# A change to a kernel

A Trainium2 kernel in Tile for eight cores. Each change is traced through the code before it is run; then its result is given, and at the end why.

## The inputs

From the reference program:

~~~python
kernel_name = 'mk_perceiver_d1_seqx_r4_9c0083'
~~~

The reference program's inputs, by name, type and shape, before any split over the cores:

~~~text
x: bfloat16 [2, 256, 256]
ctx_1024: bfloat16 [2, 4096, 256]
L0_xattn_w_q: bfloat16 [256, 1024]
L0_xattn_w_k: bfloat16 [256, 1024]
L0_xattn_w_v: bfloat16 [256, 1024]
L0_xattn_w_o: bfloat16 [1024, 256]
L0_attn_Wq: bfloat16 [256, 1024]
L0_attn_Wkv: bfloat16 [256, 2048]
L0_attn_Wo: bfloat16 [1024, 256]
L0_attn_pre_proj: bfloat16 [16, 16]
L0_attn_post_proj: bfloat16 [16, 16]
L0_attn_mem_k: bfloat16 [16, 16, 64]
L0_attn_mem_v: bfloat16 [16, 16, 64]
L0_ffn_w_gate: bfloat16 [768, 256]
L0_ffn_w_up: bfloat16 [768, 256]
L0_ffn_w_down: bfloat16 [256, 768]
~~~

## The kernel

This version passes the check below.

~~~python
from concourse import bass, mybir
from concourse.libnrt import (
    PhysicalAddress,
    get_dma_mask_from_physical,
    logical_to_physical_core_id,
)
BF = mybir.dt.bfloat16
F32 = mybir.dt.float32
I16 = mybir.dt.int16
U16 = mybir.dt.uint16
ALU = mybir.AluOpType
ACTF = mybir.ActivationFunctionType
AX = mybir.AxisListType
POOL = mybir.EngineType.Pool
ALL8 = [list(range(8))]
QMAX = 32767.0
SAFE = 60.0
def input_shard_spec():
    grp = ("core_b", "hbm")
    all8 = ("core_a", "core_b", "hbm")
    return {
        "x": ("core_a", None, None),
        "ctx_1024": ("core_a", "hbm", None),
        "L0_xattn_w_q": (None, grp),
        "L0_xattn_w_k": (None, grp),
        "L0_xattn_w_v": (None, grp),
        "L0_ffn_w_gate": (all8, None),
        "L0_ffn_w_up": (all8, None),
        "L0_ffn_w_down": (all8, None),
    }
def _peers(arm):
    me = arm.logical % 8
    base = arm.logical - me
    out = []
    for r in range(8):
        phys = logical_to_physical_core_id(base + r, arm.node_id_4, trn_type="TRN2")
        out.append((r, phys, PhysicalAddress.from_phys(phys)))
    return me, int(arm) % 128, out
def _engine_sets(src, peers, wanted):
    legal = {r: get_dma_mask_from_physical(src, phys) for r, phys, _ in peers if r in wanted}
    far = [r for r in wanted if legal[r] != 0xFFFF]
    near = [r for r in wanted if legal[r] == 0xFFFF]
    masks, taken = {}, 0
    if far:
        per = max(1, 8 // max(len(far), 1)) if near else 8 // len(far)
        pool = [e for e in range(16) if legal[far[0]] >> e & 1]
        for k, r in enumerate(far):
            m = sum(1 << e for e in pool[k * per : (k + 1) * per])
            masks[r] = m
            taken |= m
    if near:
        pool = [e for e in range(16) if not taken >> e & 1]
        per = len(pool) // len(near)
        for k, r in enumerate(near):
            masks[r] = sum(1 << e for e in pool[k * per : (k + 1) * per])
    return masks
def _transfer(mask, src, dst, pa, sem):
    return bass.RemoteDMATransfer(
        dma_engine_mask=mask,
        srcs=[src],
        dsts=[bass.Dst(dst, rid=pa.rid, pnc=pa.pnc, write_sem=sem)],
    )
def kernel(tc, ins, outs):
    nc = tc.nc
    out = outs[0]
    x = ins["x"]
    ctx = ins["ctx_1024"]
    V, S, T, G, SP = nc.vector, nc.scalar, nc.tensor, nc.gpsimd, nc.sync
    r_v = V.partition_id() % 4
    r_sp = SP.partition_id() % 4
    with tc.sbuf_pool(name="main", bufs=1) as mp:
        ctxn = mp.tile([128, 16, 256], BF, name="ctxn")
        cv = ctx[0].rearrange("(p c) d -> p c d", c=16)
        xt = mp.tile([128, 2, 256], BF, name="xt")
        wq = mp.tile([128, 2, 256], BF, name="wq")
        wk = mp.tile([128, 2, 256], BF, name="wk")
        wv = mp.tile([128, 2, 256], BF, name="wv")
        SP.dma_start(out=xt[:], in_=x[0].rearrange("(c p) d -> p c d", p=128))
        S.dma_start(out=ctxn[:, 0:4, :], in_=cv[:, 0:4, :])
        SP.dma_start(out=wk[:], in_=ins["L0_xattn_w_k"][:, :].rearrange("(c p) n -> p c n", p=128))
        S.dma_start(out=ctxn[:, 4:8, :], in_=cv[:, 4:8, :])
        SP.dma_start(out=wq[:], in_=ins["L0_xattn_w_q"][:, :].rearrange("(c p) n -> p c n", p=128))
        SP.dma_start(out=ctxn[:, 8:12, :], in_=cv[:, 8:12, :])
        SP.dma_start(out=ctxn[:, 12:16, :], in_=cv[:, 12:16, :])
        SP.dma_start(out=wv[:], in_=ins["L0_xattn_w_v"][:, :].rearrange("(c p) n -> p c n", p=128))
        wgu = mp.tile([96, 2, 256], BF, name="wgu")
        SP.dma_start(out=wgu[:, 0, :], in_=ins["L0_ffn_w_gate"][:, :])
        SP.dma_start(out=wgu[:, 1, :], in_=ins["L0_ffn_w_up"][:, :])
        wdn = mp.tile([32, 768], BF, name="wdn")
        SP.dma_start(out=wdn[:], in_=ins["L0_ffn_w_down"][:, :])
        idb = mp.tile([128, 128], BF, name="idb")
        G.memset(idb[:], 0.0)
        G.affine_select(out=idb[:], in_=idb[:], compare_op=ALU.not_equal, fill=1.0, base=0,
                        pattern=[[-1, 128]], channel_multiplier=1)
        mhalf = mp.tile([128, 2], F32, name="mhalf")
        G.memset(mhalf[:], -0.5)
        pid4 = mp.tile([128, 4], F32, name="pid4")
        pid1 = mp.tile([128, 1], F32, name="pid1")
        G.memset(pid4[:], 0.0)
        V.tensor_copy(pid1[:], pid4[:, bass.ds(r_v, 1)])
        warm = mp.tile([128, 2], F32, name="warm")
        S.activation(warm[:], mhalf[:], ACTF.Exp)
        VA = mp.tile([128, 32, 4, 65], BF, name="VA")
        ctxT = mp.tile([128, 4, 2, 512], BF, name="ctxT")
        ctxR = [mp.tile([128, 2, 2, 512], BF, name=f"ctxR{h}") for h in range(2)]
        def layernorm(src, dst, tag):
            p, n = src[0].shape[0], len(src)
            st = mp.tile([p, n, 6], F32, name=f"st{tag}")
            mv = mp.tile([p, n, 2], F32, name=f"mv{tag}")
            ve = mp.tile([p, n], F32, name=f"ve{tag}")
            rs = mp.tile([p, n], F32, name=f"rs{tag}")
            for k in range(n):
                V.bn_stats(out=st[:, k, :], in_=src[k])
                V.bn_aggr(out=mv[:, k, :], in_=st[:, k, :])
            V.tensor_scalar(ve[:], mv[:, :, 1], 1e-5, None, ALU.add)
            G.tensor_tensor(rs[:], ve[:], mhalf[0:p, 0:n], ALU.pow)
            def apply(k):
                V.tensor_scalar(dst[k], src[k], mv[:, k, 0:1], rs[:, k : k + 1], ALU.subtract, ALU.mult)
            return apply
        KT = mp.tile([128, 2, 4096], BF, name="KT")
        qT = mp.tile([128, 2, 256], BF, name="qT")
        xn = mp.tile([128, 2, 256], BF, name="xn")
        xnT = mp.tile([128, 2, 256], BF, name="xnT")
        on = mp.tile([128, 2, 4, 64], BF, name="on")
        oT = [mp.tile([128, 2, 128], BF, name=f"oT{t}") for t in range(2)]
        wTg = mp.tile([128, 4, 96], BF, name="wTg")
        wTd = mp.tile([128, 6, 32], BF, name="wTd")
        oT_all = [mp.tile([128, 4, 2, 128], BF, name=f"oT_all{t}") for t in range(2)]
        wt_all_gu = mp.tile([128, 4, 8, 96], BF, name="wt_all_gu")
        wt_all_d = mp.tile([128, 8, 6, 32], BF, name="wt_all_d")
        mx_all = mp.tile([4, 8], F32, name="mx_all")
        mh_all = mp.tile([1, 8], F32, name="mh_all")
        yall = mp.tile([64, 8, 256], BF, name="yall")
        sg = mp.tile([96, 2, 8], F32, name="sg")
        rg = mp.tile([96, 2, 8], F32, name="rg")
        tg = mp.tile([96, 2, 8, 32], F32, name="tg")
        qg = mp.tile([96, 2, 8, 32], I16, name="qg")
        dg = mp.tile([96, 2, 8, 32], BF, name="dg")
        sd = mp.tile([32, 24], F32, name="sd")
        rd = mp.tile([32, 24], F32, name="rd")
        td = mp.tile([32, 24, 32], F32, name="td")
        qd = mp.tile([32, 24, 32], I16, name="qd")
        dd = mp.tile([32, 24, 32], BF, name="dd")
        wgv = wgu[:].rearrange("p t (b e) -> p t b e", e=32)
        wdv0 = wdn[:].rearrange("p (b e) -> p b e", e=32)
        sgb, rgb = (t[:].unsqueeze(3).broadcast_to([96, 2, 8, 32]) for t in (sg, rg))
        sdb, rdb = (t[:].unsqueeze(2).broadcast_to([32, 24, 32]) for t in (sd, rd))
        deq = [
            lambda: V.tensor_reduce(sg[:], wgv, AX.X, ALU.max, apply_absolute_value=True),
            lambda: V.tensor_reduce(sd[:], wdv0, AX.X, ALU.max, apply_absolute_value=True),
            lambda: (V.tensor_scalar(sg[:], sg[:], 1.0 / 7.0, 1e-12, ALU.mult, ALU.max),
                     V.tensor_scalar(sd[:], sd[:], 1.0 / 7.0, 1e-12, ALU.mult, ALU.max),
                     V.reciprocal(rg[:], sg[:]), V.reciprocal(rd[:], sd[:])),
            lambda: G.tensor_tensor(tg[:], wgv, rgb, ALU.mult),
            lambda: G.tensor_tensor(td[:], wdv0, rdb, ALU.mult),
            lambda: V.tensor_scalar(qg[:], tg[:], 7.0, -8.0, ALU.min, ALU.max),
            lambda: V.tensor_scalar(qd[:], td[:], 7.0, -8.0, ALU.min, ALU.max),
            lambda: V.tensor_tensor(dg[:], qg[:], sgb, ALU.mult),
            lambda: V.tensor_tensor(dd[:], qd[:], sdb, ALU.mult),
        ]
        wo = mp.tile([128, 8, 256], BF, name="wo")
        aWq = mp.tile([128, 2, 1024], BF, name="aWq")
        aWkv = mp.tile([128, 2, 2048], BF, name="aWkv")
        aWo = mp.tile([128, 8, 256], BF, name="aWo")
        preE = mp.tile([128, 16], BF, name="preE")
        postE = mp.tile([128, 16], BF, name="postE")
        memk = mp.tile([16, 16, 64], BF, name="memk")
        memv = mp.tile([128, 16, 64], BF, name="memv")
        xown = mp.tile([64, 256], BF, name="xown")
        idf = mp.tile([128, 128], F32, name="idf")
        KT2 = mp.tile([128, 8, 272], BF, name="KT2")
        V2 = mp.tile([96, 3, 1024], BF, name="V2")
        xT2 = mp.tile([128, 2, 272], BF, name="xT2")
        Qbd = mp.tile([128, 8, 8, 4, 8], BF, name="Qbd")
        Pm = mp.tile([128, 8, 288], BF, name="Pm")
        m8 = mp.tile([128, 8], F32, name="m8")
        BDpre = mp.tile([128, 16, 8], BF, name="BDpre")
        BDpost = mp.tile([128, 16, 8], BF, name="BDpost")
        m8s = mp.tile([128, 8], F32, name="m8s")
        i4 = mp.tile([128, 8], F32, name="i4")
        c4 = mp.tile([128, 8], F32, name="c4")
        q4 = mp.tile([128, 1], F32, name="q4")
        tpos = mp.tile([128, 35], F32, name="tpos")
        cm = mp.tile([128, 35], BF, name="cm")
        cmask = mp.tile([128, 32], BF, name="cmask")
        gate = []
        late = mybir.DependencyInfo(mybir.DependencyClass.Sync, mybir.DependencyReason.DATA)
        def late_pool():
            G.memset(memv[:], 0.0)
            G.tensor_copy(idf[:], idb[:])
            G.memset(yall[:], 0.0)
            G.memset(xT2[:, :, 0:16], 0.0)
            G.memset(Qbd[:], 0.0)
            G.memset(Pm[:], 0.0)
            G.iota(i4[:], pattern=[[4, 8]], base=0, channel_multiplier=0, allow_small_or_imprecise_dtypes=True)
            G.iota(tpos[:], pattern=[[1, 35]], base=-3, channel_multiplier=0, allow_small_or_imprecise_dtypes=True)
        def late_dma(**kw):
            tc.add_manual_dep(SP.dma_start(**kw).ins, gate[3].ins.name, late, reason="behind the ctx exchange")
        def late_loads():
            late_dma(out=wo[:], in_=ins["L0_xattn_w_o"][:, :].rearrange("(c p) n -> p c n", p=128))
            late_dma(out=aWq[:], in_=ins["L0_attn_Wq"][:, :].rearrange("(c p) n -> p c n", p=128))
            late_dma(out=aWkv[:], in_=ins["L0_attn_Wkv"][:, :].rearrange("(c p) n -> p c n", p=128))
            late_dma(out=aWo[:], in_=ins["L0_attn_Wo"][:, :].rearrange("(c p) n -> p c n", p=128))
            pre, post = ins["L0_attn_pre_proj"], ins["L0_attn_post_proj"]
            for src, dst in ((pre, preE), (post, postE)):
                late_dma(out=dst[:], in_=src[:, :].unsqueeze(1).broadcast_to([16, 8, 16]))
            late_dma(out=memk[:], in_=ins["L0_attn_mem_k"][:, :, :].rearrange("h m d -> m h d"))
            late_dma(out=memv[0:16, :, :], in_=ins["L0_attn_mem_v"][:, :, :].rearrange("h m d -> m h d"))
            late_dma(
                out=xown[:],
                in_=x[0].rearrange("(i r) d -> r i d", r=4)[bass.ds(r_sp, 1), :, :].rearrange("o i d -> (o i) d"),
            )
        def late_constants():
            V.tensor_reduce(m8[:], idf[:].rearrange("p (h i) -> p i h", i=8), AX.X, ALU.add)
            V.tensor_scalar(m8s[:], m8[:], 0.125, None, ALU.mult)
            m8sb = m8s[:].unsqueeze(1).broadcast_to([128, 16, 8])
            m8b = m8[:].unsqueeze(1).broadcast_to([128, 16, 8])
            G.tensor_tensor(BDpre[:], preE[:].unsqueeze(2).broadcast_to([128, 16, 8]), m8sb, ALU.mult)
            G.tensor_tensor(BDpost[:], postE[:].unsqueeze(2).broadcast_to([128, 16, 8]), m8b, ALU.mult)
            V.tensor_tensor(c4[:], i4[:], m8[:], ALU.mult)
            V.tensor_reduce(q4[:], c4[:], AX.X, ALU.add)
        def late_constants2(bank):
            V.tensor_scalar(cm[:], tpos[:], q4[:], -1e30, ALU.is_gt, ALU.mult)
            V.tensor_copy(cmask[:], cm[:, bass.ds(3 - r_v, 32)])
            mk = bank.tile([128, 8, 16], BF, name="pj", tag="pj")
            for c in range(8):
                T.transpose(mk[:, c, :], memk[:, 2 * c : 2 * c + 2, :], idb[0:16, 0:16])
            V.tensor_copy(KT2[:, :, 0:16], mk[:])
        with (
            tc.psum_pool(name="ps_sc", bufs=2) as psc,
            tc.psum_pool(name="ps_acc", bufs=1) as pacc,
            tc.psum_pool(name="ps_pj", bufs=2) as ppj,
            tc.sbuf_pool(name="ptp", bufs=4) as ptp,
        ):
            kmx = mp.tile([128, 24], F32, name="kmx")
            kjunk = mp.tile([128, 2, 512], BF, name="kjunk")
            kbd = mp.tile([128, 2], BF, name="kbd")
            qabs = mp.tile([128, 2, 256], BF, name="qabs")
            okc = mp.tile([128, 1], F32, name="okc")
            okj = mp.tile([128, 8], F32, name="okj")
            one1 = mp.tile([128, 1], F32, name="one1")
            flag = mp.tile([1, 1], mybir.dt.int32, name="flag")
            def bound_keys():
                G.memset(kbd[:], 0.0)
                for hf in range(2):
                    sl = slice(64 * hf, 64 * hf + 64)
                    V.tensor_reduce(kbd[sl, hf : hf + 1], kmx[sl, :], AX.X, ALU.max, apply_absolute_value=True)
            def bound_check():
                bd = ppj.tile([128, 8], F32, name="pj", tag="pj")
                for q in range(2):
                    for pr in range(2):
                        o = 4 * q + 2 * pr
                        T.matmul(bd[:, o : o + 2], lhsT=qabs[:, pr, 128 * q : 128 * q + 128], rhs=kbd[:],
                                 start=True, stop=True, skip_group_check=True)
                V.tensor_scalar(okj[:], bd[:], 8.0 * SAFE, None, ALU.is_le, ALU.add, accum_out=okc[:])
            def bound_flag():
                tot = ppj.tile([1, 1], F32, name="pj", tag="pj")
                T.matmul(tot[:], lhsT=okc[:], rhs=one1[:], start=True, stop=True)
                V.tensor_scalar(flag[:], tot[:], 1023.5, None, ALU.is_lt)
            def exact_softmax():
                ks = mp.tile([128, 4096], BF, name="ks")
                vs = mp.tile([128, 32, 65], BF, name="vs")
                qs = mp.tile([128, 128], BF, name="qs")
                ax = mp.tile([128, 8, 65], F32, name="ax")
                mj = mp.tile([128, 4], F32, name="mj")
                nm = mp.tile([128, 1], F32, name="nm")
                hm = mp.tile([128, 2], F32, name="hm")
                G.memset(hm[:], 0.0)
                for hf in range(2):
                    G.memset(hm[64 * hf : 64 * hf + 64, hf : hf + 1], 1.0)
                def score_block(j):
                    sc = psc.tile([128, 1024], F32, name="sc", tag="sc")
                    for b in range(2):
                        T.matmul(sc[:, 512 * b : 512 * b + 512], lhsT=qs[:],
                                 rhs=ks[:, 1024 * j + 512 * b : 1024 * j + 512 * b + 512],
                                 start=True, stop=True, skip_group_check=True)
                    return sc
                with tc.For_i(0, 8) as i:
                    pr, pq = i // 4, i // 2
                    hf = i % 2
                    V.tensor_scalar(qs[:], qT[:].rearrange("p a (q n) -> p (a q) n", q=2)[:, bass.ds(pq, 1), :]
                                    .rearrange("p o n -> p (o n)"), hm[:, bass.ds(hf, 1)], None, ALU.mult)
                    V.tensor_copy(ks[:], KT[:, bass.ds(pr, 1), :].rearrange("p o n -> p (o n)"))
                    V.tensor_copy(vs[:], VA[:, :, bass.ds(pr * 2 + hf, 1), :].rearrange("p c o e -> p c (o e)"))
                    pa = ppj.tile([128, 65], F32, name="pj", tag="pj")
                    for j in range(4):
                        V.tensor_reduce(mj[:, j : j + 1], score_block(j)[:], AX.X, ALU.max)
                    V.tensor_reduce(nm[:], mj[:], AX.X, ALU.max)
                    V.tensor_scalar(nm[:], nm[:], -0.125, None, ALU.mult)
                    for j in range(4):
                        sc = score_block(j)
                        pe = ptp.tile([128, 1024], BF, name="pt", tag="pt")
                        S.activation(pe[:], sc[:], ACTF.Exp, bias=nm[:], scale=0.125)
                        tp = ppj.tile([128, 1024], BF, name="pj", tag="pj")
                        for c in range(8):
                            T.transpose(tp[:, 128 * c : 128 * c + 128], pe[:, 128 * c : 128 * c + 128], idb[:])
                        pt = ptp.tile([128, 1024], BF, name="pt", tag="pt")
                        V.tensor_copy(pt[:], tp[:])
                        for c in range(8):
                            T.matmul(pa[:], lhsT=pt[:, 128 * c : 128 * c + 128], rhs=vs[:, 8 * j + c, :],
                                     start=(j == 0 and c == 0), stop=(j == 3 and c == 7))
                    V.tensor_copy(ax[:, bass.ds(i, 1), :].rearrange("p o n -> p (o n)"), pa[:])
                for q in range(2):
                    for pr in range(2):
                        V.tensor_copy(acc[q][:, 2 * pr : 2 * pr + 2, :], ax[:, 4 * pr + 2 * q : 4 * pr + 2 * q + 2, :])
            def unit_src(u):
                h, o = u // 2, u % 2
                t = ctxT[:, h, :, :] if h < 4 else ctxR[(h - 4) // 2][:, h % 2, :, :]
                return lambda k, a, n: t[:, k, 256 * o + a : 256 * o + a + n]
            def k_proj(u):
                src = unit_src(u)
                kp = ppj.tile([128, 2, 256], F32, name="pj", tag="pj")
                for pr in range(2):
                    for k in range(2):
                        T.matmul(kp[:, pr, :], lhsT=wk[:, k, 128 * pr : 128 * pr + 128], rhs=src(k, 0, 256),
                                 start=k == 0, stop=k == 1)
                gate.append(V.tensor_scalar(KT[:, :, 256 * u : 256 * u + 256], kp[:], 1.0, None, ALU.mult, ALU.max,
                                            accum_out=kmx[:, u : u + 1]))
            def key_min(u):
                if u % 2:
                    V.tensor_scalar(kjunk[:], KT[:, :, 256 * u - 256 : 256 * u + 256], 1.0, None, ALU.mult, ALU.min,
                                    accum_out=kmx[:, 16 + u // 2 : 17 + u // 2])
            def v_proj(u, evac):
                src = unit_src(u)
                vp = ppj.tile([128, 2, 4, 64], F32, name="pj", tag="pj")
                for c in range(2):
                    for k in range(2):
                        T.matmul(vp[:, c, :, :], lhsT=src(k, 128 * c, 128), rhs=wv[:, k, :], start=k == 0, stop=k == 1)
                evac(VA[:, 2 * u : 2 * u + 2, :, 0:64], vp[:])
            acc = [pacc.tile([128, 4, 65], F32, name=f"acc{q}") for q in range(2)]
            pts = {}
            def scores(ch):
                sc = psc.tile([128, 2, 2, 256], F32, name="sc", tag="sc")
                for pr in range(2):
                    for hf in range(2):
                        T.matmul(sc[:, hf, pr, :],
                                 lhsT=KT[64 * hf : 64 * hf + 64, pr, 128 * ch : 128 * ch + 128],
                                 rhs=qT[64 * hf : 64 * hf + 64, pr, :], start=True, stop=True,
                                 skip_group_check=True)
                pt = ptp.tile([128, 2, 2, 256], BF, name="pt", tag="pt")
                S.activation(pt[:], sc[:], ACTF.Exp, scale=0.125)
                pts[ch] = pt
            def pv(ch, qs=(0, 1)):
                pt = pts[ch]
                for q in qs:
                    for pr in range(2):
                        for hf in range(2):
                            h = 2 * pr + hf
                            T.matmul(acc[q][:, h, :], lhsT=pt[:, hf, pr, 128 * q : 128 * q + 128], rhs=VA[:, ch, h, :],
                                     start=(ch == 0 and h == 0), stop=(ch == 31), skip_group_check=True)
            def ctx_transpose(h, tp):
                for c in range(4):
                    for k in range(2):
                        T.transpose(tp[:, k, 128 * c : 128 * c + 128],
                                    ctxn[:, 4 * h + c, 128 * k : 128 * k + 128], idb[:])
            sched = {mybir.EngineType.PE, mybir.EngineType.DVE, mybir.EngineType.Activation}
            with tc.manual_schedule(engines=sched):
                xn_apply = layernorm([xt[:, k, :] for k in range(2)], [xn[:, k, :] for k in range(2)], "x")
                tq = psc.tile([128, 2, 2, 512], BF, name="sc", tag="sc")
                ctx_transpose(0, tq[:, 0, :, :])
                S.copy(ctxT[:, 0, :, :], tq[:, 0, :, :])
                xn_apply(0)
                xn_apply(1)
                tp = ppj.tile([128, 2, 256], BF, name="pj", tag="pj")
                for t in range(2):
                    for k in range(2):
                        T.transpose(tp[:, k, 128 * t : 128 * t + 128], xn[:, t, 128 * k : 128 * k + 128], idb[:])
                V.tensor_copy(xnT[:], tp[:])
                k_proj(0)
                qp = ppj.tile([128, 2, 256], F32, name="pj", tag="pj")
                for pr in range(2):
                    for k in range(2):
                        T.matmul(qp[:, pr, :], lhsT=wq[:, k, 128 * pr : 128 * pr + 128], rhs=xnT[:, k, :],
                                 start=k == 0, stop=k == 1)
                S.copy(qT[:], qp[:])
                ctx_transpose(1, tq[:, 1, :, :])
                V.tensor_copy(ctxT[:, 1, :, :], tq[:, 1, :, :])
                k_proj(1)
            def keep_warm(dst, n):
                for _ in range(n):
                    T.matmul(dst, lhsT=idb[:, 0 : dst.shape[0]], rhs=KT[:, 0, 0:512], start=True, stop=True,
                             skip_group_check=True)
            def unit(u):
                scores(2 * u)
                if u >= 14:
                    pv(2 * u - 2)
                scores(2 * u + 1)
                if u == 15:
                    bound_flag()
                if u < 2:
                    tp = ppj.tile([128, 2, 512], BF, name="pj", tag="pj")
                    ctx_transpose(2 + u, tp[:])
                    V.tensor_copy(ctxT[:, 2 + u, :, :], tp[:])
                if u + 2 < 16:
                    k_proj(u + 2)
                if 0 < u < 14:
                    pv(2 * u - 2)
                v_proj(u, S.copy if u < 10 and u % 2 else V.tensor_copy)
                if u > 0:
                    pv(2 * u - 1)
                if u == 2:
                    late_loads()
                    S.activation(qabs[:], qT[:], ACTF.Abs)
                if u > 1 and deq:
                    deq.pop(0)()
                if u == 2:
                    key_min(1)
                if u > 0 and u + 2 < 16:
                    key_min(u + 2)
            G.memset(VA[:, :, :, 64:65], 1.0)
            with tc.manual_schedule(engines=sched):
                unit(0)
                unit(1)
            with tc.collective(replica_groups=ALL8, shared_outs=[ctxR[0][:], ctxR[1][:]], sems=2, stream="c") as cc:
                for arm in tc.SwitchCoreId([POOL], n=256):
                    me, src, peers = _peers(arm)
                    _, phys, pa = peers[me ^ 1]
                    mask = get_dma_mask_from_physical(src, phys)
                    for h in range(2):
                        cc.remote_dma_fused([
                            _transfer(mask, ctxT[:, 2 * h : 2 * h + 2, :, :], ctxR[h][:], pa, cc.sems[h].sem)])
                for h in range(2):
                    cc.wait_inc(cc.sems[h], 16, acquire=[ctxR[h][:]])
            G.memset(one1[:], 1.0)
            late_pool()
            with tc.manual_schedule(engines=sched):
                for u in range(2, 16):
                    unit(u)
                    if u == 11:
                        tp = ppj.tile([128, 576], BF, name="pj", tag="pj")
                        for t in range(2):
                            for k in range(2):
                                T.transpose(tp[:, 96 * (2 * t + k) : 96 * (2 * t + k) + 96],
                                            dg[:, t, 4 * k : 4 * k + 4, :], idb[0:96, 0:96])
                        for k in range(6):
                            T.transpose(tp[:, 384 + 32 * k : 384 + 32 * k + 32], dd[:, 4 * k : 4 * k + 4, :],
                                        idb[0:32, 0:32])
                        V.tensor_copy(wTg[:], tp[:, 0:384].rearrange("p (t e) -> p t e", e=96))
                        V.tensor_copy(wTd[:], tp[:, 384:576].rearrange("p (t e) -> p t e", e=32))
                    if u == 9:
                        late_constants()
                    if u == 10:
                        late_constants2(ppj)
                    if u == 13:
                        bound_keys()
                    if u == 14:
                        bound_check()
                for q in range(2):
                    pv(30, (q,))
                    pv(31, (q,))
            unsafe = nc.values_load(flag[0:1, 0:1], min_val=0, max_val=1)
            with tc.If(unsafe > 0):
                exact_softmax()
            with tc.manual_schedule(engines=sched):
                rden = mp.tile([128, 2, 4], F32, name="rden")
                for q in range(2):
                    V.reciprocal(rden[:, q, :], acc[q][:, :, 64])
                    V.tensor_tensor(on[:, q, :, :], acc[q][:, :, 0:64],
                                    rden[:, q, :].unsqueeze(2).broadcast_to([128, 4, 64]), ALU.mult)
                dm = psc.tile([128, 1024], F32, name="sc", tag="sc")
                keep_warm(dm[:, 0:512], 1)
                for q in range(2):
                    tp = ppj.tile([128, 2, 128], BF, name="pj", tag="pj")
                    for pr in range(2):
                        T.transpose(tp[:, pr, :], on[:, q, 2 * pr : 2 * pr + 2, :], idb[:])
                    (V.tensor_copy if q else S.copy)(oT[q][:], tp[:])
        with tc.collective(replica_groups=ALL8, shared_outs=[wt_all_gu[:], wt_all_d[:]], sems=1, stream="w") as cc:
            (rw,) = cc.sems
            inc = 0
            for arm in tc.SwitchCoreId([POOL], n=256):
                me, src, peers = _peers(arm)
                masks = _engine_sets(src, peers, range(8))
                for t in range(4):
                    cc.remote_dma_fused([
                        _transfer(masks[r], wTg[:, t, :], wt_all_gu[:, t, me, :], pa, rw.sem) for r, _, pa in peers])
                cc.remote_dma_fused([
                    _transfer(masks[r], wTd[:], wt_all_d[:, me, :, :], pa, rw.sem) for r, _, pa in peers])
            cc.wait_inc(rw, 5 * 16, acquire=[wt_all_gu[:], wt_all_d[:]])
        with tc.collective(replica_groups=ALL8, shared_outs=[oT_all[0][:], oT_all[1][:]], sems=2, stream="o") as cc:
            for arm in tc.SwitchCoreId([POOL], n=256):
                me, src, peers = _peers(arm)
                mine = [r for r in range(8) if r // 4 == me // 4]
                masks = _engine_sets(src, peers, mine)
                for t in range(2):
                    cc.remote_dma_fused([
                        _transfer(masks[r], oT[t][:], oT_all[t][:, me % 4, :, :], pa, cc.sems[t].sem)
                        for r, _, pa in peers if r in mine])
            for t in range(2):
                cc.wait_inc(cc.sems[t], 16, acquire=[oT_all[t][:]])
        with tc.psum_pool(name="ps_x2", bufs=1) as px2, tc.psum_pool(name="ps2", bufs=7) as p2:
            def bank(shape, dt=F32):
                return p2.tile(shape, dt, name="bk", tag="bk")
            oTo = mp.tile([128, 8, 64], BF, name="oTo")
            xTo = mp.tile([128, 2, 64], BF, name="xTo")
            x1n = mp.tile([128, 2, 256], BF, name="x1n")
            negm = mp.tile([128, 8], F32, name="negm")
            ssum = mp.tile([128, 8], F32, name="ssum")
            rsum = mp.tile([128, 8], F32, name="rsum")
            BDg = mp.tile([128, 8, 128], BF, name="BDg")
            AT = mp.tile([96, 3, 8, 128], BF, name="AT")
            oT2 = [mp.tile([128, 4, 64], BF, name=f"oT2{i}") for i in range(2)]
            x2p = px2.tile([64, 256], F32, name="x2p")
            def k_half(t, i, evac):
                kp = bank([128, 4, 128])
                for c4 in range(4):
                    for k in range(2):
                        c = 4 * i + c4
                        T.matmul(kp[:, c4, :], lhsT=aWkv[:, k, 128 * c : 128 * c + 128],
                                 rhs=xT2[:, k, 16 + 128 * t : 144 + 128 * t], start=k == 0, stop=k == 1)
                evac(KT2[:, 4 * i : 4 * i + 4, 16 + 128 * t : 144 + 128 * t], kp[:])
            def v_block(jc, n):
                m = (96, 96, 80)[jc]
                vp = bank([96, 512])
                if jc == 0:
                    T.matmul(vp[0:m, :], lhsT=idb[:, 0:96], rhs=memv[:, 8 * n : 8 * n + 8, :], start=True, stop=False)
                for k in range(2):
                    T.matmul(vp[0:m, :], lhsT=xT2[:, k, 96 * jc : 96 * jc + m],
                             rhs=aWkv[:, k, 1024 + 512 * n : 1024 + 512 * n + 512],
                             start=(k == 0 and jc > 0), stop=k == 1)
                return lambda evac: evac(V2[0:m, jc, 512 * n : 512 * n + 512], vp[0:m, :])
            def dots(groups):
                dp = bank([128, sum(48 + 32 * g for g in groups)])
                spans, o = [], 0
                for g in groups:
                    n = 48 + 32 * g
                    for c2 in range(2):
                        for hq in range(4):
                            c = 2 * hq + c2
                            T.matmul(dp[32 * hq : 32 * hq + 32, o : o + n], lhsT=Qbd[:, c, g, :, :],
                                     rhs=KT2[:, c, 0:n], start=c2 == 0, stop=c2 == 1, skip_group_check=True)
                    spans.append((g, o, n))
                    o += n
                ds_ = mp.tile([128, o], BF, name=f"ds{groups[0]}")
                return spans, dp, ds_
            xps = {}
            def mix(spans, ds_):
                xp = bank(ds_.shape)
                T.matmul(xp[:], lhsT=BDpre[:], rhs=ds_[:], start=True, stop=False, skip_group_check=True)
                for g, o, n in spans:
                    T.matmul(xp[:, o + n - 32 : o + n], lhsT=idb[:], rhs=cmask[:], start=False,
                             stop=True, skip_group_check=True)
                    xps[g] = xp[:, o : o + n]
            def rowmax(g):
                V.tensor_reduce(negm[:, g : g + 1], xps[g], AX.X, ALU.max, negate=True)
            def expo(g):
                S.activation(Pm[:, g, 0 : 48 + 32 * g], xps[g], ACTF.Exp, bias=negm[:, g : g + 1],
                             accum_out=ssum[:, g : g + 1])
            def rden2(g, eng):
                V.reciprocal(rsum[:, g : g + 2], ssum[:, g : g + 2])
                for k in (g + 1, g):
                    eng.tensor_scalar(BDg[:, k, :], BDpost[:].rearrange("p k i -> p (k i)"), rsum[:, k : k + 1], None,
                                      ALU.mult)
            def attn_t(j0, j1, g0, g1, evac):
                ap = bank([96, j1 - j0, g1 - g0, 128])
                for jc in range(j0, j1):
                    for g in range(g0, g1):
                        T.matmul(ap[:, jc - j0, g - g0, :], lhsT=Pm[:, g, 96 * jc : 96 * jc + 96],
                                 rhs=BDg[:, g, :], start=True, stop=True, skip_group_check=True)
                evac(AT[:, j0:j1, g0:g1, :], ap[:])
            hf32 = mp.tile([64, 1, 256], F32, name="hf32")
            wdv = wt_all_d[:].rearrange("p r c e -> p c r e")
            x2s = mp.tile([64, 256], F32, name="x2s")
            def gate_up(hT, t):
                pp = bank([128, 384])
                for c in range(6):
                    for k in range(2):
                        w = wt_all_gu[:, 2 * t + k, :, :].rearrange("p r e -> p (r e)")
                        T.matmul(pp[:, 64 * c : 64 * c + 64], lhsT=w[:, 128 * c : 128 * c + 128],
                                 rhs=hT[:, 64 * k : 64 * k + 64], start=k == 0, stop=k == 1)
                return pp
            st1 = mp.tile([128, 1], F32, name="st1")
            st4 = mp.tile([128, 4], F32, name="st4")
            hT0 = mp.tile([128, 128], BF, name="hT0")
            sg0 = mp.tile([128, 384], F32, name="sg0")
            ag = mp.tile([128, 384], F32, name="ag")
            au = mp.tile([128, 384], F32, name="au")
            sl0 = mp.tile([128, 384], F32, name="sl0")
            pr0 = mp.tile([128, 384], F32, name="pr0")
            m1 = mp.tile([1, 1], F32, name="m1")
            m4 = mp.tile([4, 1], F32, name="m4")
            gh = mp.tile([1, 1], F32, name="gh")
            gm = mp.tile([4, 1], F32, name="gm")
            sv = mp.tile([128, 5], F32, name="sv")
            iv = mp.tile([128, 5], F32, name="iv")
            s_h, s_u, s_g, s_2, s_o = (sv[:, k : k + 1] for k in range(5))
            i_h, i_u, i_g, i_2, i_o = (iv[:, k : k + 1] for k in range(5))
            hi = mp.tile([128, 128], I16, name="hi")
            hT1 = mp.tile([128, 128], BF, name="hT1")
            k4 = mp.tile([128, 2], F32, name="k4")
            gi = mp.tile([128, 384], I16, name="gi")
            sg1 = mp.tile([128, 384], F32, name="sg1")
            su = mp.tile([128, 384], U16, name="su")
            ui = mp.tile([128, 384], I16, name="ui")
            g2 = mp.tile([128, 384], I16, name="g2")
            oi = mp.tile([128, 384], I16, name="oi")
            ob = mp.tile([128, 384], BF, name="ob")
            hs = [slice(0, 192), slice(192, 384)]
            def share_max(src, dst, stream):
                with tc.collective(replica_groups=ALL8, shared_outs=[dst[:]], sems=1, stream=stream) as cc:
                    (rm,) = cc.sems
                    for arm in tc.SwitchCoreId([POOL], n=256):
                        me, src_, peers = _peers(arm)
                        masks = _engine_sets(src_, peers, range(8))
                        one = {r: m & -m for r, m in masks.items()}
                        cc.remote_dma_fused([
                            _transfer(one[r], src[:], dst[:, me : me + 1], pa, rm.sem) for r, _, pa in peers])
                    cc.wait_inc(rm, 8, acquire=[dst[:]])
            with tc.manual_schedule(engines=sched):
                x1p = [bank([128, 256]) for _ in range(2)]
                dm = bank([128, 512])
                for t in range(2):
                    T.matmul(x1p[t][:], lhsT=idb[:], rhs=xt[:, t, :], start=True, stop=False)
                T.matmul(x2p[:], lhsT=idb[0:64, 0:64], rhs=xown[:], start=True, stop=False)
                keep_warm(dm[:], 4)
                for t in range(2):
                    V.tensor_copy(oTo[:, :, 32 * t : 32 * t + 32],
                                  oT_all[t][:].rearrange("p a b (i r) -> p (a b) i r", r=4)
                                  [:, :, :, bass.ds(r_v, 1)].rearrange("p c i o -> p c (i o)"))
                apply = []
                for t in range(2):
                    for c in range(8):
                        T.matmul(x1p[t][:], lhsT=oT_all[t][:, c // 2, c % 2, :], rhs=wo[:, c, :], start=False,
                                 stop=c == 7)
                    apply.append(layernorm([x1p[t][:]], [x1n[:, t, :]], f"x1{t}"))
                apply[0](0)
                apply[1](0)
                for c in range(8):
                    T.matmul(x2p[:], lhsT=oTo[:, c, :], rhs=wo[:, c, :], start=False, stop=False)
                def x1_transpose(t):
                    tp = bank([128, 2, 128], BF)
                    for k in range(2):
                        T.transpose(tp[:, k, :], x1n[:, t, 128 * k : 128 * k + 128], idb[:])
                    S.copy(xT2[:, :, 16 + 128 * t : 144 + 128 * t], tp[:])
                def own_rows(t):
                    V.tensor_copy(xTo[:, :, 32 * t : 32 * t + 32],
                                  xT2[:, :, 16 + 128 * t : 144 + 128 * t].rearrange("p k (i r) -> p k i r", r=4)
                                  [:, :, :, bass.ds(r_v, 1)].rearrange("p k i o -> p k (i o)"))
                def queries(par):
                    qp = bank([128, 4, 8, 8])
                    for c in range(par, 8, 2):
                        for k in range(2):
                            T.matmul(qp[:, c // 2, :, :], lhsT=aWq[:, k, 128 * c : 128 * c + 128], rhs=xTo[:, k, :],
                                     start=k == 0, stop=k == 1)
                    for hf in range(2):
                        sl = slice(64 * hf, 64 * hf + 64)
                        (S.copy if par else V.tensor_copy)(Qbd[sl, par::2, :, 2 * par + hf, :], qp[sl, :, :, :])
                x1_transpose(0)
                own_rows(0)
                x1_transpose(1)
                own_rows(1)
                k_half(0, 0, V.tensor_copy)
                queries(0)
                queries(1)
                k_half(0, 1, S.copy)
                k_half(1, 0, V.tensor_copy)
                k_half(1, 1, S.copy)
                v_block(0, 0)(S.copy)
                d7 = dots((7,))
                V.tensor_copy(d7[2][:], d7[1][:])
                d6 = dots((6,))
                S.copy(d6[2][:], d6[1][:])
                d5 = dots((5, 4))
                mix(d7[0], d7[2])
                rowmax(7)
                S.copy(d5[2][:], d5[1][:])
                mix(d6[0], d6[2])
                expo(7)
                rowmax(6)
                d3 = dots((3, 2, 1, 0))
                V.tensor_copy(d3[2][:], d3[1][:])
                expo(6)
                mix(d5[0], d5[2])
                rowmax(5)
                rowmax(4)
                expo(5)
                expo(4)
                mix(d3[0], d3[2])
                for g in (3, 2, 1, 0):
                    rowmax(g)
                for g in (3, 2, 1, 0):
                    expo(g)
                v01 = v_block(0, 1)
                rden2(6, V)
                attn_t(0, 2, 6, 8, S.copy)
                rden2(4, V)
                v10 = v_block(1, 0)
                v01(V.tensor_copy)
                attn_t(2, 3, 5, 8, S.copy)
                rden2(2, V)
                attn_t(0, 2, 4, 6, S.copy)
                rden2(0, V)
                v10(V.tensor_copy)
                v20 = v_block(2, 0)
                attn_t(0, 2, 2, 4, S.copy)
                v20(V.tensor_copy)
                attn_t(0, 1, 0, 2, S.copy)
                v_block(1, 1)(V.tensor_copy)
                v_block(2, 1)(S.copy)
                for i in range(2):
                    op = bank([128, 4, 8, 8])
                    for c in range(4 * i, 4 * i + 4):
                        for jc in range(3):
                            kk = (96, 96, 80)[jc]
                            g0 = (0, 2, 5)[jc]
                            for hf in range(2):
                                h = 2 * c + hf
                                T.matmul(op[64 * hf : 64 * hf + 64, c % 4, g0:8, :],
                                         lhsT=V2[0:kk, jc, 64 * h : 64 * h + 64],
                                         rhs=AT[0:kk, jc, g0:8, 8 * h : 8 * h + 8], start=jc == 0, stop=jc == 2,
                                         skip_group_check=True)
                    (V.tensor_copy if i else S.copy)(oT2[i][:], op[:].rearrange("p c g i -> p c (g i)"))
                for c in range(8):
                    T.matmul(x2p[:], lhsT=oT2[c // 4][:, c % 4, :], rhs=aWo[:, c, :], start=False, stop=c == 7)
                S.activation(warm[:], oT2[0][:, 0, 0:2], ACTF.Sigmoid)
                layernorm([x2p[:]], [hf32[:, 0, :]], "x2")(0)
                hTp = bank([128, 128])
                keep_warm(bank([64, 512])[:], 5)
                for k in range(2):
                    T.transpose(hTp[:, 64 * k : 64 * k + 64], hf32[:, 0, 128 * k : 128 * k + 128], idf[0:64, 0:64])
                V.tensor_copy(hT0[:], hTp[:])
                V.tensor_reduce(st1[:], hTp[:], AX.X, ALU.max, apply_absolute_value=True)
                u0p = gate_up(hT0, 1)
                mp1 = bank([1, 128])
                T.transpose(mp1[:], st1[:], idf[:])
                V.tensor_reduce(m1[:], mp1[:], AX.X, ALU.max)
                g0p = gate_up(hT0, 0)
                V.tensor_reduce(st4[:, 0:1], u0p[:], AX.X, ALU.max, apply_absolute_value=True)
                S.activation(ag[:], g0p[:], ACTF.Abs)
                S.activation(sg0[:], g0p[:], ACTF.Sigmoid)
                S.activation(au[:], u0p[:], ACTF.Abs)
            share_max(m1, mh_all, "h")
            with tc.manual_schedule(engines=sched):
                V.tensor_reduce(st4[:, 1:2], ag[:], AX.X, ALU.max)
                V.tensor_reduce(gh[:], mh_all[:], AX.X, ALU.max)
                V.tensor_tensor_reduce(out=sl0[:], in0=sg0[:], in1=ag[:], scale=1.0, scalar=0.0, op0=ALU.mult,
                                       op1=ALU.max, accum_out=st4[:, 2:3])
                keep_warm(bank([128, 512])[:], 3)
                hp = bank([128, 1])
                T.matmul(hp[:], lhsT=gh[:].broadcast_to([1, 128]), rhs=one1[0:1, :], start=True, stop=True)
                V.tensor_scalar(s_h, hp[:], 1.0 / QMAX, 1e-12, ALU.mult, ALU.max)
                V.reciprocal(i_h, s_h)
                V.tensor_tensor_reduce(out=pr0[:], in0=sl0[:], in1=au[:], scale=1.0, scalar=0.0, op0=ALU.mult,
                                       op1=ALU.max, accum_out=st4[:, 3:4])
                S.activation(hi[:], hTp[:], ACTF.Copy, scale=i_h)
                S.activation(hT1[:], hi[:], ACTF.Copy, scale=s_h)
                keep_warm(bank([128, 512])[:], 3)
                mp4 = bank([4, 128])
                T.transpose(mp4[:], st4[:], idf[:])
                V.tensor_reduce(m4[:], mp4[:], AX.X, ALU.max)
                g1p = gate_up(hT1, 0)
                u1p = gate_up(hT1, 1)
                S.copy(x2s[:], x2p[:])
            share_max(m4, mx_all, "m")
            with tc.manual_schedule(engines=sched):
                V.tensor_reduce(gm[:], mx_all[:], AX.X, ALU.max)
                bp = bank([128, 4])
                T.matmul(bp[:], lhsT=gm[:].broadcast_to([4, 128]), rhs=idf[0:4, 0:4], start=True, stop=True)
                V.tensor_scalar(sv[:, 1:5], bp[:], 1.0 / QMAX, 1e-12, ALU.mult, ALU.max)
                V.reciprocal(iv[:, 1:5], sv[:, 1:5])
                for a in hs:
                    V.tensor_scalar(gi[:, a], g1p[:, a], i_g, None, ALU.mult)
                    S.activation(sg1[:, a], gi[:, a], ACTF.Sigmoid, scale=s_g)
                V.tensor_scalar(k4[:, 0:1], s_g, i_2, 1.0 / 65536.0, ALU.mult, ALU.mult)
                V.tensor_scalar(k4[:, 1:2], s_2, s_u, i_o, ALU.mult, ALU.mult)
                S.activation(ui[:], u1p[:], ACTF.Copy, scale=i_u)
                fp = bank([64, 8, 32])
                for a in hs:
                    V.tensor_scalar(su[:, a], sg1[:, a], 65536.0, None, ALU.mult)
                for a in hs:
                    V.scalar_tensor_tensor(g2[:, a], gi[:, a], k4[:, 0:1], su[:, a], ALU.mult, ALU.mult)
                for k, a in enumerate(hs):
                    V.scalar_tensor_tensor(oi[:, a], g2[:, a], k4[:, 1:2], ui[:, a], ALU.mult, ALU.mult)
                    S.copy(ob[:, a], oi[:, a])
                    if k == 0:
                        keep_warm(bank([128, 512])[:], 6)
                    for c in range(3 * k, 3 * k + 3):
                        T.matmul(fp[:], lhsT=ob[:, 64 * c : 64 * c + 64], rhs=wdv[:, c, :, :], start=c == 0,
                                 stop=c == 5)
            ysb = mp.tile([64, 256], BF, name="ysb")
            V.scalar_tensor_tensor(ysb[:], fp[:].rearrange("p r e -> p (r e)"), s_o[0:64, :], x2s[:], ALU.mult, ALU.add)
            with tc.collective(replica_groups=ALL8, shared_outs=[yall[:]], sems=1, stream="y") as cc:
                (ry,) = cc.sems
                for arm in tc.SwitchCoreId([POOL], n=256):
                    me, src, peers = _peers(arm)
                    _, phys0, pa0 = peers[0]
                    mask = get_dma_mask_from_physical(src, phys0)
                    cc.remote_dma_fused([_transfer(mask, ysb[:], yall[:, me, :], pa0, ry.sem)])
                    if me == 0:
                        cc.wait_inc(ry, 4 * 16 + 4 * 8, acquire=[yall[:]])
            SP.dma_start(out=out[:, :, :].rearrange("b (i r) d -> i b r d", r=4),
                         in_=yall[:].rearrange("i (b r) d -> i b r d", b=2))
~~~

## The check

Each version is built for the chip and then run in the instruction-level simulator with its race detector on. The run must end, and the outputs must be finite and agree with the reference within bounds. A version can fail by a data race, a semaphore race, a deadlock, NaN or inf, wrong values, a read of memory that it has not written, or a refusal by the build. The simulator fills memory that was never written with NaN and refuses most reads of bytes that still belong to an earlier tile. Tile gives a tile its slot at its first write; tiles of one tag take their slots in the order in which the code first writes them, while other ready work may be reordered; a deadlock over slots is found when the kernel is built.

## Change 1, to the kernel above

~~~diff
--- before.py
+++ after.py
@@ -402,7 +402,8 @@
                     late_loads()
                     S.activation(qabs[:], qT[:], ACTF.Abs)
                 if u > 1 and deq:
-                    deq.pop(0)()
+                    for _ in range(3 if u == 4 else 1):
+                        deq.pop(0)()
                 if u == 2:
                     key_min(1)
                 if u > 0 and u + 2 < 16:
@@ -426,7 +427,7 @@
             with tc.manual_schedule(engines=sched):
                 for u in range(2, 16):
                     unit(u)
-                    if u == 11:
+                    if u == 9:
                         tp = ppj.tile([128, 576], BF, name="pj", tag="pj")
                         for t in range(2):
                             for k in range(2):
@@ -439,7 +440,7 @@
                         V.tensor_copy(wTd[:], tp[:, 384:576].rearrange("p (t e) -> p t e", e=32))
                     if u == 9:
                         late_constants()
-                    if u == 10:
+                    if u == 11:
                         late_constants2(ppj)
                     if u == 13:
                         bound_keys()
~~~

### Trace

1. The diff, hunk by hunk.
   - Hunk 1: `deq.pop(0)()` runs three times at u=4 and once at other u. Buffers: sg, rg, tg, qg, dg, sd, rd, td, qd, dd.
   - Hunk 2: the weight transposes move from u==11 to u==9. They touch `ppj` tag "pj" (two slots, one bank each), tp [128,576] BF (1152 bytes), dg, dd, wTg, wTd.
   - Hunk 3: `late_constants2(ppj)` moves from u==10 to u==11. It touches cm, cmask, memk, one "pj" tile mk, and KT2[:, :, 0:16].

2. The list has nine entries, 0 to 8, and is first popped at u=2.
   - Before: entries 0 to 8 ran at u=2 to u=10.
   - Now: u=2 runs entry 0 (sg max), u=3 runs entry 1 (sd max), u=4 runs entries 2, 3 and 4 (scales and reciprocals, tg, td). Then u=5 runs qg, u=6 qd, u=7 dg, u=8 dd.
   - At u=4 seven entries remain, so three pops cannot meet an empty list. At u=9 the list is empty and `if u > 1 and deq` skips the pop. All nine still run, in the same order.

3. Could the transposes at u==9 read dg or dd before they are written? `if u == 9:` stands after `unit(u)`. dg was written at u=7 and dd at u=8, both by `V.tensor_tensor`, two and one units earlier. Tile records the cross-engine dependency and emits the semaphore. With u==9 on the old popping, dd would have come one unit too late; the triple pop is exactly what removes that.

4. Do the three pops at u=4 create a hazard among themselves? Entry 2 ends with `V.reciprocal(rg[:], sg[:]), V.reciprocal(rd[:], sd[:])`. Entries 3 and 4 on GpSimd read rgb and rdb, broadcasts of those tiles, and write tg and td. They share no output. The reads of rg and rd are tracked against the VectorE writes. Operands are all in SBUF, so the PSUM ban on GpSimd is not touched.

5. Could VectorE and GpSimd wait on each other in a ring? VectorE follows code order, since `sched` holds PE, DVE and Activation; Pool is not in it and may be reordered.
   - qg at u=5 waits for tg, which waits for the u=4 reciprocal.
   - The Pool work written earlier, `late_pool`, needs only memory and idb, and the exchange needs ctxT from before unit 2.
   - Later Pool work, BDpre and BDpost, needs m8s and m8 from VectorE at u==9. A dependency-respecting schedule cannot put that before tg, because VectorE's u=9 work lies behind qg at u=5.
   No ring forms.

6. Slots of "pj" around u=9. Unit 9 writes kp for `k_proj(11)`, then vp for `v_proj(9, ...)`, which `S.copy` evacuates as 9 is odd and below 10. The tp takes kp's slot once `gate.append(V.tensor_scalar(KT...` has read it. Unit 10 then writes kp for k_proj(12) in vp's slot after that `S.copy`, and vp of unit 10 takes tp's slot after the copies to wTg and wTd. Those copies sit in VectorE order before unit 10, and depend only on transposes earlier in PE order. The chain closes forward.

7. Around u=11: kp for k_proj(13), vp(11) evacuated by VectorE, then mk. mk's eight transposes need memk, loaded behind `gate[3]`, which is appended by `k_proj(3)` in unit 1. Its reader `V.tensor_copy(KT2[:, :, 0:16], mk[:])` follows at once, before unit 12 asks for the slot. mk is 128 columns of BF, 256 bytes, within a bank.

8. Does `late_constants2` still have its inputs, and do its outputs arrive in time? q4 comes from `late_constants()` at u==9, tpos from `late_pool`. cmask is first read in `mix` and KT2 in `dots`, both after the collectives "w" and "o" in the code. Moving one unit later leaves that order intact. At u==9 the transposes now precede `late_constants()`, but share no tile with it.

9. PSUM bits: the skill page on PSUM says a 2-byte transpose clears the bits of its bank. tp and mk have whole "pj" banks to themselves while live, and the open accumulations are in acc0 and acc1, separate banks: psc takes four, acc two, pj two, eight in all. tp's pieces start at 192-byte and 64-byte multiples with even lengths, so element pairs stay in aligned words.

10. Values: identical arithmetic in identical order on each tile; wTg and wTd are written once, before collective "w" sends them. No tile grows.

11. Forecast: nothing found fails. The riskiest new access is the read of dd at u==9, closed by dd being popped at u=8 because `3 if u == 4 else 1` advances the list by two. The version should meet the check.

Verdict before the run: it passes the check (chance of passing: 95 in 100).

### Result

The version passed the check.

## Why change 1 passed

A near version produced NaN or inf:

~~~text
concourse.bass_interp.WorkerFailure: Worker process crashed during simulation: 2 (exit code 1), 3 (exit code 1), 4 (exit code 1), 7 (exit code 1), 8 (exit code 1)
Worker 2 raised bass_rust.NonfiniteError: pj_1164 has 49152 nan elements, 100%
(The other workers' errors are in this exception's `raised`, and on stderr.)
~~~

From that version to this one:

~~~diff
--- before.py
+++ after.py
@@ -403,5 +403,6 @@
                     S.activation(qabs[:], qT[:], ACTF.Abs)
                 if u > 1 and deq:
-                    deq.pop(0)()
+                    for _ in range(3 if u == 4 else 1):
+                        deq.pop(0)()
                 if u == 2:
                     key_min(1)
@@ -427,5 +428,5 @@
                 for u in range(2, 16):
                     unit(u)
-                    if u == 7:
+                    if u == 9:
                         tp = ppj.tile([128, 576], BF, name="pj", tag="pj")
                         for t in range(2):
@@ -440,5 +441,5 @@
                     if u == 9:
                         late_constants()
-                    if u == 10:
+                    if u == 11:
                         late_constants2(ppj)
                     if u == 13:
~~~

The easiest place to break is the transposing block, which reads `dg` and `dd` right after `unit(u)`. Those tiles are written only by the last two of the nine `deq` entries, indices 7 and 8.

With `for _ in range(3 if u == 4 else 1)`, entries 0 and 1 run at u=2 and u=3, entries 2 to 4 at u=4, and then one per unit: `qg` at u=5, `qd` at 6, `dg` at 7, `dd` at 8. The block under `if u == 9:` therefore comes after both writes in code order, and Tile orders the transposes behind them.

The near version popped one entry per unit and transposed at u==7, when only entries 0 to 5 (the last being `qg`) had been popped. `dg` was due at u=9 and `dd` at u=10, so both tiles were still unwritten. The simulator fills unwritten memory with NaN, and the message reports `pj_1164` with 49152 elements, all NaN. That equals 128 × 384, the read `tp[:, 0:384]` copied into `wTg`, so that copy is the likely failing instruction.

The deciding rule comes from code order: in straight code, outside a `For_i` body, a tile gets its value only from writes traced before the read.

The early block also needs a `pj` slot. `tp` follows `kp` and `vp`, and its two readers follow at once, before unit 10 asks for a slot.

On a chip. No chip run of this version is shown, and a pass in the simulator leaves that open.

The trace in hindsight. The forecast was right. Steps 2 and 3 decided it, counting the pops and placing `dg` at u=7 and `dd` at u=8 ahead of the block at u==9. Recounts agree: nine entries, seven left at u=4, eight banks in use. The near run confirms the importance of the order that step 3 checked. The pass bears out, for the simulator, the slot chain of steps 6 and 7 and the absence of a ring in step 5. No run of step 3's variant, u==9 with the old popping, is shown.

To carry over. When a consumer of lazily popped work is moved to an earlier loop trip, count the pops trip by trip and check that the entries writing its operands have run before that trip's read.
